# A change to a kernel

A Trainium2 kernel in raw Bass. Each change is traced through the code before it is run; then its result is given, and at the end why.

## The inputs

From the reference program:

~~~python
kernel_name = 'mk_flamingo_gated_d2_seqx_r8_b738f5'
~~~

The reference program's inputs, by name, type and shape:

~~~text
x: float32 [8, 128, 256]
ctx_2048: float32 [8, 128, 256]
mask_Bx1x2048_fk1: float32 [8, 1, 256]
g_xattn: float32 [2]
g_ffn: float32 [2]
L0_xattn_Wq: float32 [128, 128]
L0_xattn_bq: float32 [128]
L0_xattn_Wk: float32 [128, 128]
L0_xattn_bk: float32 [128]
L0_xattn_Wv: float32 [128, 128]
L0_xattn_bv: float32 [128]
L0_ffn_w1: float32 [1024, 256]
L0_ffn_b1: float32 [1024]
L0_ffn_w2: float32 [256, 1024]
L0_ffn_b2: float32 [256]
L1_ffn_router_w: float32 [256, 8]
L1_ffn_router_b: float32 [8]
L1_ffn_expert_w: float32 [8, 256, 256]
L1_ffn_expert_b: float32 [8, 256]
L1_ffn_out_w: float32 [256, 256]
L1_ffn_out_b: float32 [256]
~~~

## The kernel

This version passes the check below. Parts that the changes do not touch are left out, as marked.

~~~python
import concourse.bass as bass
import numpy as np
from concourse import mybir
from contextlib import ExitStack
def gated_cross_attention_blocks(nc, x_in, ctx_in, mask_rows, mask_cols, g_xattn, g_ffn,
                                 wq_t, bq_in, wk_t, bk_in, wv_t, bv_in,
                                 w1_t, b1_in, w2_t, b2_in,
                                 router_w, router_b, expert_w, expert_b, out_w, out_b, out):
    f32, bf16, u16, u32 = mybir.dt.float32, mybir.dt.bfloat16, mybir.dt.uint16, mybir.dt.uint32
    ALU, ACT, AX = mybir.AluOpType, mybir.ActivationFunctionType, mybir.AxisListType
    NB, T, F = x_in.shape
    P = 128
    H0, D0 = 16, T // 16
    H1, D1 = 16, F // 16
    NP = H0 // 2
    HID = w1_t.shape[1]
    HC = HID // P
    FC = F // P
    NE = router_w.shape[1]
    EPS_LN, EPS_Q = 1e-5, 1e-5
    SCALE0, SCALE1 = float(D0) ** -0.5, float(D1) ** -0.5
    ROUND = 12582912.0
    MASKED = -1e30
    NT, SLOTS = 6, 8
    NSTACK = 5
    def bf16_bits(v):
        u = int(np.float32(v).view(np.uint32))
        return (u + 0x7FFF + ((u >> 16) & 1)) >> 16
    def bf16_value(bits):
        return float(np.uint32(bits << 16).view(np.float32))
# ... lines 31 to 43 left out
    c_iota = nc.inline_tensor(np.tile(np.arange(NE, dtype=np.float32), (P, NB)), "c_iota").ap()
    qk_rows = nc.dram_tensor("qk_rows", (2, P, SLOTS, F), bf16, kind="Internal").ap()
    maxima = nc.dram_tensor("maxima", (2, 2, NP * F), bf16, kind="Internal").ap()
    mask_less_one = nc.dram_tensor("mask_less_one", (NB, F), bf16, kind="Internal").ap()
    stack = ExitStack()
    with stack:
        def sb(name, shape, dt=f32):
            return stack.enter_context(nc.sbuf_tensor(name, shape, dt))
        def sem(name):
            return stack.enter_context(nc.semaphore(name))
        PS = stack.enter_context(nc.psum_tensor("PS", [P, 8, 512], f32))
# ... lines 55 to 68 left out
        w2f = sb("w2f", [P, HC, F])
        w1q = sb("w1q", [P, FC, HID], bf16)
        w2q = sb("w2q", [P, HC, F], bf16)
        b1 = sb("b1", [P, HID])
        b2 = sb("b2", [P, F])
        rw = sb("rw", [P, FC, NE])
        rb = sb("rb", [P, NE])
        ew = [w[:, :, :].rearrange("p a b -> p (a b)").rearrange("p (e d) -> p e d", e=NE) for w in (w1f, w2f)]
        ow = sb("ow", [P, FC, F])
        ob = sb("ob", [P, F])
        g_raw = sb("g_raw", [P, 4])
# ... lines 80 to 99 left out
        hi_parts, mid_parts, lo_parts = [parts[:, n:n + 1 + 5 - 2 * n:5 - 2 * n, :] for n in range(3)]
        qst = sb("qst", [P, NSTACK, NP, F], bf16)
        kst = sb("kst", [P, NSTACK, NP, 2, F], bf16)
        vsb = sb("vsb", [P, 2, P])
        VW = 4 * (P + D0)
# ... lines 105 to 119 left out
        ozs = sb("ozs", [P, 2 * F])
        xq = sb("xq", [P, NB, FC, P], bf16)
        hs = wide[:, 0:2 * HID].rearrange("p (a h) -> p a h", a=2)
        hg = wide[:, 2 * HID:4 * HID].rearrange("p (a h) -> p a h", a=2)
        hr = sb("hr", [P, 2, HID])
        hq = sb("hq", [P, 2, HC, P], bf16)
        y_ffn = sb("y_ffn", [P, F])
        flat_k = kst[:, :, :, :, :].rearrange("p a b c d -> p (a b c d)").bitcast(f32)
        flat_q = qst[:, :, :, :].rearrange("p a b c -> p (a b c)").bitcast(f32)
        NH2 = P // D1
        KA = 3
        kz = flat_k[:, 0:2 * FC * NH2 * P].rearrange("p (a c v s) -> p a c v s", a=2, c=FC, v=NH2)
        qt = nat[:, :].rearrange("p (a c t) -> p a c t", a=2, c=FC)
        kt = rest[:, 0:F].rearrange("p (c s) -> p c s", c=FC)
        dif = flat_q[:, 0:2 * H1 * P].rearrange("p (a h s) -> p a h s", a=2, h=H1)
        pt = hs[:, :, :].rearrange("p a (h t) -> p a h t", h=NH2)
        vaug = sb("vaug", [P, 3, H1, D1 + 1])
        m1 = sb("m1", [P, 2, 2, NH2])
        rz1 = sb("rz1", [P, H1])
        xn3 = ozs[:, :].rearrange("p (a f) -> p a f", a=2)
        R0 = 320
        xt = sb("xt", [P, NB, FC, P])
        eb = hg[:, :, :].rearrange("p a b -> p (a b)")
        logits = sb("logits", [P, NB, NE])
        top = sb("top", [P, NB, 8])
        topi = sb("topi", [P, NB, 8], u32)
        topf = sb("topf", [P, NB, 8])
        p2 = sb("p2", [P, 4, NB])
        oh = sb("oh", [P, 2, NB, NE])
        gates = sb("gates", [P, NB, NE])
        hb = hr[:, 0, :].rearrange("p (a f) -> p a f", a=2)
        he = hr[:, 1, :].rearrange("p (a f) -> p a f", a=2)
        acc = sb("acc", [P, 2, F])
        acct = sb("acct", [P, 2, FC, P])
        yo = sb("yo", [P, 2, F])
        names = """ld_x ld_x2 ld_ctx ld_ctx2 ld_qk ld_v ld_mask ld_const ld_gate ld_w ld_rest
            free_stored st_mask masks_stored setup_pool setup_zero mask_ready ident_ready gate_ready tanh_ready
            zero_lower zero_upper zero_v
            wsum_done wsum_ps wscale_done w1_done w2_done w1_abs ln_x ln_mv ln_rstd ln_pool
            xn_ready qk_ps v_ps nat_ready hi_ready rest_ready mid_ready v_ready split_chain split_ready stored stacked vz_ready
            s_ps s_max m_parts m_ps m_rows m_stored m_stacked t_ps prob_ready o_ps o_read z_recip o_scaled v_evac x0_ready mv1_ready rstd1
            dve_chain
            a_round a_ps a_bf h_ps h_lin h_gelu h_scales h_round h_rps h_bf y_ps y_read x1_ready mv2 rstd2 pool_chain
            c_xn c_ps c_evac c_kz c_kza c_vaug c_s c_dif c_exp c_tps c_pt c_ops c_oread x2_ready mv3 rstd3
            d_xn d_ps d_xt d_router d_chain d_e d_gates
            e_ps e_lin e_gelu e_acc e_tps e_acct e_yps e_y e_out ld_eb""".split()
        S = {n: sem(n) for n in names}
        block = stack.enter_context(nc.Block())
        def pair(u):
            return (u % 2) * 4 + u // 2
        def both(tile):
            return tile[:, :].rearrange("p (w t) -> p w t", w=2)
        LAST = NB + 4
        QUANTISE_X = {(LAST - 2, 11): 0, (LAST - 2, 12): 1, (LAST - 1, 7): 2, (LAST - 1, 8): 3, (LAST - 1, 9): 4,
                      (LAST, 10): 5, (LAST, 11): 6, (LAST, 14): 7}
        TURN_X = {(LAST - 1, 2): 0, (LAST - 1, 3): 1, (LAST - 1, 6): 2, (LAST - 1, 7): 3,
                  (LAST, 2): 4, (LAST, 3): 5, (LAST, 4): 6, (LAST, 5): 7}
        def bcast(ap1d, n):
            return ap1d.partition_broadcast(n)
        @block.sync
        def _(sp):
            def load(name, *pairs):
                for dst, src in pairs:
                    sp.dma_start(dst, src).then_inc(S[name], 16)
            load("ld_x", (xs[:, 0, :], x_in[0]))
# ... lines 185 to 189 left out
            for w in range(2):
                sp.dma_start(qk_rows[w, :, NT:SLOTS, :].rearrange("(h d) k t -> h d (k t)", d=D0).bitcast(u16),
                             c_free[w].rearrange("d k t -> d (k t)").unsqueeze(0).broadcast_to([H0, D0, (SLOTS - NT) * F]))\
                    .then_inc(S["free_stored"], 16)
            load("ld_ctx2", (cs[:, 1:NB, :], ctx_in[1:NB].rearrange("b p f -> p b f")))
            sp.wait_ge(S["mask_ready"], 1)
            sp.dma_start(mask_less_one, mask_b[:, :]).then_inc(S["st_mask"], 16)
            sp.wait_ge(S["st_mask"], 16)
            sp.wait_ge(S["free_stored"], 32)
            def store_masks(b):
                if b:
                    sp.wait_ge(S["stacked"], 48 * b)
                sp.dma_start(qk_rows[1, :, NT, :].rearrange("(h d) t -> d h t", d=D0)[1:4],
                             mask_less_one[b:b + 1, :].unsqueeze(1).broadcast_to([3, H0, F])).then_inc(S["masks_stored"], 16)
            def store_parts(b):
                sp.wait_ge(S["split_ready"], b + 1)
                both = parts[:, :, :].rearrange("p n t -> p (n t)")
                dst = qk_rows.rearrange("w p k t -> p w (k t)")
                for n0, first, far in ((0, 3, 3), (3, 2, 4), (5, 1, 5)):
                    src = bass.AP(both.tensor, both.offset, [list(both.ap[0]), [far * F, 2], [1, first * F]])
                    sp.dma_start(dst[:, :, n0 * F:(n0 + first) * F], src).then_inc(S["stored"], 16)
            def load_stacks(b):
                sp.wait_ge(S["stored"], 48 * (b + 1))
                sp.wait_ge(S["masks_stored"], 16 * (b + 1))
                if b >= NSTACK:
                    sp.wait_ge(S["t_ps"], NP * (b - NSTACK + 1))
                z = b % NSTACK
                rows = qk_rows.rearrange("w (a e d) k t -> w (e d k) a t", a=NP, e=2)
                sp.dma_start(qst[:, z], rows[0]).then_inc(S["stacked"], 16)
                for e in range(2):
                    r = slice(64 * e, 64 * e + 64)
                    sp.dma_start(kst[r, z, :, e, :], rows[1, r]).then_inc(S["stacked"], 16)
            def store_maxima(b):
                sp.wait_ge(S["m_rows"], b + 1)
                if b:
                    sp.wait_ge(S["m_stacked"], 32 * b)
                sp.dma_start(maxima.rearrange("l e (a t) -> (l e a) t", a=NP), mrows[:, :, :].rearrange("k a t -> k (a t)"))\
                    .then_inc(S["m_stored"], 16)
            def load_maxima(b):
                sp.wait_ge(S["m_stored"], 16 * (b + 1))
                sp.wait_ge(S["s_ps"], 16 * (b + 1))
                for e in range(2):
                    sp.dma_start(qst[64 * e + NT:64 * e + SLOTS, b % NSTACK].rearrange("p a f -> p (a f)"), maxima[:, e, :])\
                        .then_inc(S["m_stacked"], 16)
            for i in range(NB + 3):
                if i < NB:
                    store_masks(i)
                    store_parts(i)
                if i >= 3:
                    store_maxima(i - 3)
                    load_maxima(i - 3)
                if i < NB:
                    load_stacks(i)
                if i == 0:
                    load("ld_const", (ident[:, :], c_ident), (src_mask[:, :, :], mask_cols),
                         (g_raw[:, 0:2], bcast(g_xattn, P)), (g_raw[:, 2:4], bcast(g_ffn, P)),
                         (causal[:, :], c_causal), (head_of[:, :], c_head), (iota_e[:, :], c_iota))
                    load("ld_v", (wv[:, :], wv_t), (bv[:, :], bcast(bv_in, P)))
                if i == 1:
                    load("ld_w", (w1f[:, :, :], w1_t.rearrange("(c p) h -> p c h", p=P)),
                         (w2f[:, :, :], w2_t.rearrange("(c p) f -> p c f", p=P)))
                if i == 2:
                    load("ld_gate", (gate_mask[:, :, :], bcast(mask_rows, P)))
                if i == 3:
                    load("ld_rest", (b1[:, :], bcast(b1_in, P)), (b2[:, :], bcast(b2_in, P)),
                         (rw[:, :, :], router_w.rearrange("(c p) e -> p c e", p=P)), (rb[:, :], bcast(router_b, P)),
                         (ow[:, :, :], out_w.rearrange("(c p) f -> p c f", p=P)), (ob[:, :], bcast(out_b, P)))
            sp.wait_ge(S["w1_done"], 3)
            sp.wait_ge(S["w2_done"], 3)
            for c in range(FC):
                sp.dma_start(ew[c], expert_w[:, c * P:(c + 1) * P, :].rearrange("e p d -> p e d"))\
                    .then_inc(S["ld_eb"], 16)
            sp.wait_ge(S["h_round"], NB)
            sp.dma_start(eb.rearrange("p (e d) -> p e d", e=NE), bcast(expert_b, P)).then_inc(S["ld_eb"], 16)
            for b in range(NB):
                sp.wait_ge(S["e_y"], b + 1)
                sp.dma_start(out[b], yo[:, b % 2, :]).then_inc(S["e_out"], 16)
                sp.wait_ge(S["e_out"], 16 * (b + 1))
        @block.gpsimd
        def _(pool):
            chain = [0]
            def link(ins):
                chain[0] += 1
                ins.then_inc(S["pool_chain"], 1)
                pool.wait_ge(S["pool_chain"], chain[0])
            link(pool.memset(power[:, :], -0.5))
            def rstd_of(n, b, ready, value, done):
                pool.wait_ge(S[ready], value)
                link(pool.tensor_scalar(var_eps[:, n, b:b + 1], mv[n][:, b, 1:2], EPS_LN, None, ALU.add))
                pool.tensor_tensor(rstd[:, n, b:b + 1], var_eps[:, n, b:b + 1], power[:, 0:1], ALU.pow)\
                    .then_inc(S[done], 1)
            for b in range(NB):
                rstd_of(0, b, "ln_mv", b + 1, "ln_rstd")
                if b < NSTACK:
                    pool.memset(kst[0:64, b, :, 1, :].bitcast(f32), 0.0).then_inc(S["zero_lower"], 1)
            pool.memset(vaug[:, :, :, :], 1.0).then_inc(S["setup_pool"], 1)
            def split(b):
                pool.wait_ge(S["hi_ready"], b + 1)
                if b:
                    pool.wait_ge(S["stored"], 48 * b)
                pool.tensor_tensor(both(rest), both(nat), hi_parts, ALU.subtract).then_inc(S["rest_ready"], 1)
                pool.wait_ge(S["mid_ready"], b + 1)
                pool.tensor_tensor(lo_parts, both(rest), mid_parts, ALU.subtract)\
                    .then_inc(S["split_ready"], 1)
            def spread_v(b):
                pool.wait_ge(S["v_evac"], b + 1)
                if b == 0:
                    pool.wait_ge(S["zero_v"], 1)
# ... lines 298 to 306 left out
                        .rearrange("p r (j y) -> p r j y", j=4)[:, :, :, 0:D0]
                    src = vsb[:, st, :].rearrange("p (j r d) -> p r j d", j=4, r=4)
                    pool.tensor_scalar(dst, src, src_mask[:, b, st:st + 1], None, ALU.mult)\
                        .then_inc(S["vz_ready"], 1)
            def attn_out(b):
                pool.wait_ge(S["z_recip"], b + 1)
                pool.tensor_tensor(attn[:, :], ozs[:, 0:F], recip_z[:, :], ALU.mult).then_inc(S["o_scaled"], 1)
                pool.wait_ge(S["o_scaled"], b + 1)
                if b == 0:
                    pool.wait_ge(S["gate_ready"], 1)
                link(pool.tensor_tensor(attn[:, :], attn[:, :], gate_mask[:, b, :], ALU.mult))
                pool.tensor_tensor(xs[:, b, :], xs[:, b, :], attn[:, :], ALU.add).then_inc(S["x0_ready"], 1)
            for i in range(NB + 6):
                if i < NB:
                    split(i)
                if i >= 6:
                    rstd_of(1, i - 6, "mv1_ready", i - 5, "rstd1")
                if 5 <= i < NB + 5:
                    attn_out(i - 5)
                if 3 <= i < NB + 3:
                    spread_v(i - 3)
            def round_hidden(b):
                pool.wait_ge(S["h_scales"], b + 1)
                if b >= 2:
                    pool.wait_ge(S["h_rps"], b - 1)
                pool.tensor_scalar(hr[:, b % 2, :], hg[:, b % 2, :], amax2[:, b, 3:4], ROUND, ALU.mult, ALU.add)\
                    .then_inc(S["h_round"], 1)
            for i in range(NB + 6):
                if i >= 6:
                    rstd_of(2, i - 6, "mv2", i - 5, "rstd2")
                if 2 <= i < NB + 2:
                    round_hidden(i - 2)
            def augment_v(b):
                if b >= 3:
                    pool.wait_ge(S["c_ops"], b - 2)
                pool.tensor_copy(vaug[:, b % 3, :, 0:D1], cs[:, b, :].rearrange("p (h d) -> p h d", h=H1))\
                    .then_inc(S["c_vaug"], 1)
            for i in range(NB + 3):
                if i < NB:
                    augment_v(i)
                if i >= 3:
                    rstd_of(3, i - 3, "mv3", i - 2, "rstd3")
        @block.scalar
        def _(act):
            act.wait_ge(S["setup_zero"], 1)
            for z in range(NSTACK):
                act.activation(kst[64:P, z, :, 0, :].bitcast(f32),
                               zero[64:P, 0:1].unsqueeze(2).broadcast_to([64, NP, F // 2]), ACT.Copy)\
                    .then_inc(S["zero_upper"], 1)
            def sum_magnitudes(w, src, scratch):
                act.wait_ge(S["ld_w"], 32)
                act.activation(scratch[:, :, :].rearrange("p a b -> p (a b)"), src[:, :, :].rearrange("p a b -> p (a b)"),
                               ACT.Abs, accum_out=wsum[:, w:w + 1]).then_inc(S["w1_abs"], 1)
# ... lines 360 to 370 left out
            def middle_parts(b):
                act.wait_ge(S["rest_ready"], b + 1)
                act.activation(mid_parts, both(rest), ACT.Copy).then_inc(S["mid_ready"], 1)
            def exps(b, u):
                n = NP * b + u
                act.wait_ge(S["t_ps"], n + 1)
                if n >= 4:
                    act.wait_ge(S["o_ps"], n // 2 * 2 - 2)
                bank = 2 + 2 * (u % 2)
                act.activation(prob[:, u % 4, :], PS[:, bank:bank + 2, :].rearrange("p a f -> p (a f)"),
                               ACT.Exp, scale=SCALE0).then_inc(S["prob_ready"], 1)
            def evac_maxima(b):
                act.wait_ge(S["m_ps"], b + 1)
                if b:
                    act.wait_ge(S["m_stored"], 16 * b)
                act.activation(mrows[:, :, :].rearrange("p a t -> p (a t)"),
                               PS[0:2 * H0, 7, 0:P].bitcast(bf16), ACT.Copy).then_inc(S["m_rows"], 1)
            def evac_v(b):
                act.wait_ge(S["v_ps"], b + 1)
                if b:
                    act.wait_ge(S["vz_ready"], 2 * b)
                act.activation(vsb[:, :, :].rearrange("p a o -> p (a o)"), PS[:, 7, 0:2 * P], ACT.Copy)\
                    .then_inc(S["v_evac"], 1)
            def evac_oz(b):
                act.wait_ge(S["o_ps"], 8 * (b + 1))
                if b:
                    act.wait_ge(S["o_scaled"], b)
                act.activation(ozs[:, :], PS[:, 6, :], ACT.Copy).then_inc(S["o_read"], 1)
            def evac_x(b):
                act.wait_ge(S["a_ps"], b + 1)
                act.activation(xq[:, b, :, :].rearrange("p c t -> p (c t)"), PS[:, 7, 0:F], ACT.Copy, bias=-ROUND)\
                    .then_inc(S["a_bf"], 1)
            for i in range(NB + 5):
                for u in range(NP):
                    if 4 <= i < NB + 4:
                        exps(i - 4, u)
                    if (i, u) in TURN_X:
                        evac_x(TURN_X[i, u])
                    if i < NB and u == 0:
                        evac_qk(i)
                    if i >= 5 and u == 1:
                        evac_oz(i - 5)
                    if i < NB and u == 2:
                        middle_parts(i)
                    if 3 <= i < NB + 3 and u == 3:
                        evac_v(i - 3)
                    if 3 <= i < NB + 3 and u == 5:
                        evac_maxima(i - 3)
                if i == 2:
                    act.wait_ge(S["ld_const"], 16 * 7)
                    act.activation(tg[:, :], g_raw[:, :], ACT.Tanh).then_inc(S["tanh_ready"], 1)
                if i == 3:
                    sum_magnitudes(0, w1f, hs)
                    sum_magnitudes(1, w2f, hg)
            def gelu(b):
                act.wait_ge(S["h_lin"], b + 1)
                if b >= 2:
                    act.wait_ge(S["h_round"], b - 1)
                act.activation(hg[:, b % 2, :], hs[:, b % 2, :], ACT.Gelu).then_inc(S["h_gelu"], 1)
            def evac_h(b):
                act.wait_ge(S["h_rps"], b + 1)
                if b >= 2:
                    act.wait_ge(S["y_ps"], b - 1)
                act.activation(hq[:, b % 2, :, :].rearrange("p c t -> p (c t)"),
                               PS[:, 2:4, :].rearrange("p a f -> p (a f)"), ACT.Copy, bias=-ROUND)\
                    .then_inc(S["h_bf"], 1)
# ... lines 437 to 460 left out
            def exp1(b, hf):
                act.wait_ge(S["c_dif"], 2 * b + hf + 1)
                d = dif[:, b % 2, hf * NH2:(hf + 1) * NH2, :].rearrange("p h s -> p (h s)")
                act.activation(d, d, ACT.Exp, scale=SCALE1).then_inc(S["c_exp"], 1)
            def evac_p(b, hf):
                n = 2 * b + hf
                act.wait_ge(S["c_tps"], n + 1)
                if n >= 2:
                    act.wait_ge(S["c_ops"], (n - 2) // 2 + 1)
                act.activation(pt[:, hf, :, :].rearrange("p h t -> p (h t)"),
                               PS[:, 4:6, :].rearrange("p a f -> p (a f)"), ACT.Copy).then_inc(S["c_pt"], 1)
            def evac_x3(b):
                act.wait_ge(S["d_ps"], b + 1)
                act.activation(xt[:, b, :, :].rearrange("p c t -> p (c t)"), PS[:, 7, 0:F], ACT.Copy)\
                    .then_inc(S["d_xt"], 1)
            for i in range(NB + 5):
# ... lines 477 to 489 left out
            def gelu_experts(n):
                act.wait_ge(S["e_lin"], n + 1)
                if n >= 2:
                    act.wait_ge(S["e_acc"], 2 * (n - 1))
                act.activation(he[:, n % 2, :], hb[:, n % 2, :], ACT.Gelu_apprx_tanh).then_inc(S["e_gelu"], 1)
            def evac_acc(b):
                act.wait_ge(S["e_tps"], b + 1)
                if b >= 2:
                    act.wait_ge(S["e_yps"], b - 1)
                act.activation(acct[:, b % 2, :, :].rearrange("p c t -> p (c t)"), PS[:, 4, 0:F], ACT.Copy)\
                    .then_inc(S["e_acct"], 1)
            for n in range(4 * NB + 3):
                if n < 4 * NB:
# ... lines 503 to 506 left out
        def _(dve):
            chain = [0]
            def link(ins):
                chain[0] += 1
                ins.then_inc(S["dve_chain"], 1)
                dve.wait_ge(S["dve_chain"], chain[0])
            def stats_of(n, b, done):
                link(dve.bn_stats(stats[:, b % 2, :], xs[:, b, :]))
                dve.bn_aggr(mv[n][:, b, :], stats[:, b % 2, :]).then_inc(S[done], 1)
            def normalise(n, b, dst):
                return dve.tensor_scalar(dst, xs[:, b, :], mv[n][:, b, 0:1], rstd[:, n, b:b + 1],
                                         ALU.subtract, ALU.mult)
            dve.memset(zero[:, :], 0.0).then_inc(S["setup_zero"], 1)
            dve.memset(ones[:, :], 1.0)
            link(dve.memset(oz[:, :], 0.0))
# ... lines 522 to 524 left out
            def norm_x(b):
                dve.wait_ge(S["ln_rstd"], b + 1)
                if b >= 2:
                    dve.wait_ge(S["qk_ps"], b - 1)
                normalise(0, b, xn[:, b % 2, :]).then_inc(S["xn_ready"], 1)
            def row_max(b, k):
                n = 16 * b + k
                dve.wait_ge(S["s_ps"], n + 1)
                if k == 0 and b:
                    dve.wait_ge(S["m_parts"], 2 * b)
                pr, tt = k // 2, k % 2
                dve.tensor_reduce(m32[:, tt, :, pr], PS[:, k % 2, :].rearrange("p (e s) -> p e s", e=2),
                                  AX.X, ALU.max, negate=True).then_inc(S["s_max"], 1)
            def split_maxima(b):
                dve.wait_ge(S["s_max"], 16 * (b + 1))
                if b:
                    dve.wait_ge(S["m_ps"], b)
                dve.tensor_copy(mparts[:, :, 0, :, :], m32[:, :, :, :]).then_inc(S["m_parts"], 1)
                dve.wait_ge(S["m_parts"], 2 * b + 1)
                dve.tensor_tensor(mparts[:, :, 1, :, :], m32[:, :, :, :], mparts[:, :, 0, :, :], ALU.subtract)\
                    .then_inc(S["m_parts"], 1)
            def recip_sums(b):
                dve.wait_ge(S["o_read"], b + 1)
                if b:
                    dve.wait_ge(S["x0_ready"], b)
                dve.reciprocal(recip_z[:, :], ozs[:, F:2 * F]).then_inc(S["z_recip"], 1)
            def stats_x0(b):
                dve.wait_ge(S["x0_ready"], b + 1)
                stats_of(1, b, "mv1_ready")
            def weight_scales():
                dve.wait_ge(S["wsum_ps"], 1)
                link(dve.tensor_scalar(wmean[:, :], PS[:, 6, 0:2], 1.0 / (HID * F), EPS_Q, ALU.mult, ALU.max))
                dve.tensor_scalar(mean127[:, :], wmean[:, :], 1.0 / 127.0, None, ALU.mult)
                dve.reciprocal(wscale[:, :], wmean[:, :]).then_inc(S["wscale_done"], 1)
                dve.wait_ge(S["wscale_done"], 1)
            def quantise_weights(w, src, dst, done, step):
# ... lines 561 to 565 left out
                elif step == 1:
                    dve.tensor_scalar(src, src, -1.0, ROUND, ALU.max, ALU.add).then_inc(S[done], 1)
                else:
                    dve.tensor_scalar(dst[:, :, :].rearrange("p a b -> p (a b)"), src, ROUND, None, ALU.subtract)\
                        .then_inc(S[done], 1)
            def scales(a, inv, w, b):
                link(dve.tensor_scalar(a[:, 1:2], a[:, 0:1], EPS_Q, None, ALU.max))
                dve.tensor_scalar(inv, a[:, 1:2], mean127[:, w:w + 1], None, ALU.mult)
                link(dve.reciprocal(a[:, 2:3], a[:, 1:2]))
                return dve.tensor_scalar(a[:, 3:4], a[:, 2:3], 127.0, None, ALU.mult)
            def quantise_x(b):
                dve.wait_ge(S["rstd1"], b + 1)
# ... lines 578 to 587 left out
            dve.wait_ge(S["ld_x"], 16)
            stats_of(0, 0, "ln_mv")
            norm_x(0)
            dve.wait_ge(S["ld_mask"], 16)
            dve.tensor_scalar(mask_b[:, :], mask_f[:, :], -1.0, None, ALU.add).then_inc(S["mask_ready"], 1)
            dve.wait_ge(S["ld_x2"], 16)
            for b in range(1, NB):
                stats_of(0, b, "ln_mv")
            dve.memset(vz[:, :, :, :], 0.0).then_inc(S["zero_v"], 1)
            for i in range(NB + 5):
                if i + 1 < NB:
                    norm_x(i + 1)
                for k in range(16):
                    if 2 <= i < NB + 2:
                        row_max(i - 2, k)
                    if k == 6 and i >= 5:
                        recip_sums(i - 5)
                    if k == 10 and 4 <= i < 7:
                        quantise_weights(0, w1f, w1q, "w1_done", i - 4)
                    if k == 10 and 7 <= i < 10:
                        quantise_weights(1, w2f, w2q, "w2_done", i - 7)
                    if (i, k) in QUANTISE_X:
                        quantise_x(QUANTISE_X[i, k])
                    if k == 13 and i >= 5:
                        stats_x0(i - 5)
                if 2 <= i < NB + 2:
                    split_maxima(i - 2)
                if i == 1:
                    dve.wait_ge(S["ld_const"], 16 * 7)
                    dve.tensor_copy(ident_b[:, :], ident[:, :]).then_inc(S["ident_ready"], 1)
                    for c in range(4):
                        dve.tensor_copy(causal_b[:, c, :], causal[:, :])
                if i == 3:
                    dve.wait_ge(S["tanh_ready"], 1)
                    dve.wait_ge(S["ld_gate"], 16)
                    dve.tensor_scalar(gate_mask[:, :, :], gate_mask[:, :, :], tg[:, 0:1], None, ALU.mult)\
                        .then_inc(S["gate_ready"], 1)
                    weight_scales()
            def hidden(b):
                dve.wait_ge(S["h_ps"], b + 1)
# ... lines 628 to 636 left out
            def hidden_scales(b):
                dve.wait_ge(S["h_gelu"], b + 1)
                link(dve.tensor_reduce(amax2[:, b, 0:1], hg[:, b % 2, :], AX.X, ALU.max, apply_absolute_value=True))
                scales(amax2[:, b, :], inv2[:, b:b + 1], 1, b).then_inc(S["h_scales"], 1)
            def ffn_out(b):
                dve.wait_ge(S["y_ps"], b + 1)
                dve.scalar_tensor_tensor(out=y_ffn[:, :], in0=PS[:, 6, 0:F], scalar=inv2[:, b:b + 1],
                                         in1=b2[:, :], op0=ALU.mult, op1=ALU.add).then_inc(S["y_read"], 1)
                dve.wait_ge(S["y_read"], b + 1)
                link(dve.scalar_tensor_tensor(out=xs[:, b, :], in0=y_ffn[:, :], scalar=tg[:, 2:3], in1=xs[:, b, :],
                                              op0=ALU.mult, op1=ALU.add))
                stats_of(2, b, "mv2")
# ... lines 649 to 655 left out
            def norm_1(b):
                dve.wait_ge(S["rstd2"], b + 1)
                if b >= 2:
                    dve.wait_ge(S["c_ps"], b - 1)
                normalise(2, b, xn[:, b % 2, :]).then_inc(S["c_xn"], 1)
            def spread_k(b):
                dve.wait_ge(S["c_evac"], 2 * (b + 1))
                if b == 0:
                    dve.wait_ge(S["t_ps"], NP * NB)
                if b >= 2:
                    dve.wait_ge(S["c_s"], 2 * (b - 1))
                for v in range(KA, NH2):
                    last = dve.tensor_scalar(kz[:, b % 2, :, v, :], kt, head_of[:, v:v + 1], None, ALU.mult)
                last.then_inc(S["c_kz"], 1)
            def less_max(b, hf):
                dve.wait_ge(S["c_s"], 2 * b + hf + 1)
                if b >= 2:
                    dve.wait_ge(S["c_tps"], 2 * (b - 2) + hf + 1)
                s = PS[:, 2 * hf:2 * hf + 2, :].rearrange("p a (h s) -> p (a h) s", h=4)
                link(dve.tensor_reduce(m1[:, b % 2, hf, :], s, AX.X, ALU.max))
                dve.tensor_tensor(dif[:, b % 2, hf * NH2:(hf + 1) * NH2, :], s,
                                  m1[:, b % 2, hf, :].unsqueeze(2).broadcast_to([P, NH2, P]), ALU.subtract)\
                    .then_inc(S["c_dif"], 1)
            def attn1_out(b):
                dve.wait_ge(S["c_ops"], b + 1)
                o = PS[:, 6, 0:H1 * (D1 + 1)].rearrange("p (h d) -> p h d", h=H1)
                link(dve.reciprocal(rz1[:, :], o[:, :, D1:D1 + 1].rearrange("p h d -> p (h d)")))
                dve.tensor_tensor(attn[:, :].rearrange("p (h d) -> p h d", h=H1), o[:, :, 0:D1],
                                  rz1[:, :].unsqueeze(2).broadcast_to([P, H1, D1]), ALU.mult).then_inc(S["c_oread"], 1)
                dve.wait_ge(S["c_oread"], b + 1)
                link(dve.scalar_tensor_tensor(out=xs[:, b, :], in0=attn[:, :], scalar=tg[:, 1:2], in1=xs[:, b, :],
                                              op0=ALU.mult, op1=ALU.add))
                stats_of(3, b, "mv3")
            def norm_3(b):
                dve.wait_ge(S["rstd3"], b + 1)
                if b >= 2:
                    dve.wait_ge(S["d_ps"], b - 1)
                normalise(3, b, xn3[:, b % 2, :]).then_inc(S["d_xn"], 1)
# ... lines 694 to 717 left out
            io = iota_e[:, :].rearrange("p (b e) -> p b e", b=NB)
            for k in range(2):
                dve.tensor_tensor(oh[:, k, :, :], io, topf[:, :, k:k + 1].broadcast_to([P, NB, NE]), ALU.is_equal)
            dve.wait_ge(S["d_e"], 1)
            link(dve.tensor_scalar(p2[:, 2, :], p2[:, 1, :], 1.0, None, ALU.add))
            link(dve.reciprocal(p2[:, 2, :], p2[:, 2, :]))
            link(dve.tensor_tensor(p2[:, 3, :], p2[:, 1, :], p2[:, 2, :], ALU.mult))
            for k in range(2):
                link(dve.tensor_tensor(oh[:, k, :, :], oh[:, k, :, :],
                                       p2[:, 2 + k, :].unsqueeze(2).broadcast_to([P, NB, NE]), ALU.mult))
            dve.tensor_tensor(gates[:, :, :], oh[:, 0, :, :], oh[:, 1, :, :], ALU.add).then_inc(S["d_gates"], 1)
            dve.wait_ge(S["d_gates"], 1)
            dve.wait_ge(S["ld_eb"], 48)
            def expert_bias(n):
                dve.wait_ge(S["e_ps"], n + 1)
                if n >= 2:
                    dve.wait_ge(S["e_gelu"], n - 1)
                c = n % 4
                dve.tensor_tensor(hb[:, n % 2, :], PS[:, n % 4, :], eb[:, 512 * c:512 * (c + 1)], ALU.add)\
                    .then_inc(S["e_lin"], 1)
            def gate_experts(n):
                dve.wait_ge(S["e_gelu"], n + 1)
                b, c = n // 4, n % 4
                for e in range(2):
                    g = gates[:, b, 2 * c + e:2 * c + e + 1]
                    h = he[:, n % 2, e * F:(e + 1) * F]
                    if c == 0 and e == 0:
                        if b >= 2:
                            dve.wait_ge(S["e_tps"], b - 1)
                        dve.tensor_scalar(acc[:, b % 2, :], h, g, None, ALU.mult).then_inc(S["e_acc"], 1)
                    else:
                        dve.wait_ge(S["e_acc"], 2 * n + e)
                        dve.scalar_tensor_tensor(out=acc[:, b % 2, :], in0=h, scalar=g, in1=acc[:, b % 2, :],
                                                 op0=ALU.mult, op1=ALU.add).then_inc(S["e_acc"], 1)
            def result(b):
                dve.wait_ge(S["e_yps"], b + 1)
                if b >= 2:
                    dve.wait_ge(S["e_out"], 16 * (b - 1))
                link(dve.tensor_tensor(yo[:, b % 2, :], PS[:, 5, 0:F], ob[:, :], ALU.add))
                dve.scalar_tensor_tensor(out=yo[:, b % 2, :], in0=yo[:, b % 2, :], scalar=tg[:, 3:4], in1=xs[:, b, :],
                                         op0=ALU.mult, op1=ALU.add).then_inc(S["e_y"], 1)
            for n in range(4 * NB + 5):
                if n < 4 * NB:
                    expert_bias(n)
                if 1 <= n <= 4 * NB:
                    gate_experts(n - 1)
                if n >= 8 and n % 4 == 0:
                    result((n - 8) // 4)
        @block.tensor
        def _(pe):
# ... lines 768 to 779 left out
            def project_v(b):
                pe.wait_ge(S["nat_ready"], 2 * min(b + 4, NB))
                if b == 0:
                    pe.wait_ge(S["ld_v"], 32)
                if b:
                    pe.wait_ge(S["m_rows"], b)
                for st in range(2):
                    mm = pe.matmul(PS[:, 7, st * P:(st + 1) * P], cs[:, b, st * P:(st + 1) * P], wv[:, :],
                                   start=True, stop=True)
                mm.then_inc(S["v_ps"], 1)
            def scores_for_max(b, k):
                n = 16 * b + k
                if k == 0:
                    pe.wait_ge(S["stacked"], 48 * (b + 1))
                    if b < NSTACK:
                        pe.wait_ge(S["zero_lower"], b + 1)
                        pe.wait_ge(S["zero_upper"], b + 1)
                if n >= 2:
                    pe.wait_ge(S["s_max"], n - 1)
                pr, tt = k // 2, k % 2
                z = b % NSTACK
                pe.matmul(PS[:, k % 2, :], qst[:, z, pr, tt * P:(tt + 1) * P],
                          kst[:, z, pr, :, :].rearrange("p e s -> p (e s)"), start=True, stop=True)\
                    .then_inc(S["s_ps"], 1)
            def turn_maxima(b):
                pe.wait_ge(S["m_parts"], 2 * (b + 1))
                pe.wait_ge(S["v_evac"], b + 1)
                if b == 0:
                    pe.wait_ge(S["ident_ready"], 1)
                for tt in range(2):
                    mm = pe.transpose(PS[0:2 * H0, 7, tt * 64:(tt + 1) * 64].bitcast(bf16),
                                      mparts[:, tt, :, :, :].rearrange("p a e k -> p (a e k)"), ident_b[:, :])
                mm.then_inc(S["m_ps"], 1)
            def scores_less_max(b, u):
                n = NP * b + u
                if u == 0:
                    pe.wait_ge(S["m_stacked"], 32 * (b + 1))
                if n >= 2:
                    pe.wait_ge(S["prob_ready"], n - 1)
                z, pr = b % NSTACK, pair(u)
                for st in range(2):
                    for e in range(2):
                        mm = pe.matmul(PS[:, 2 + 2 * (u % 2) + st, e * F:(e + 1) * F],
                                       kst[:, z, pr, e, st * P:(st + 1) * P], qst[:, z, pr, :], start=True, stop=True)
                mm.then_inc(S["t_ps"], 1)
            def weigh_values(b, g):
                r, st = g // 2, g % 2
                pe.wait_ge(S["prob_ready"], NP * b + 2 * r + 2)
                if g == 0:
                    pe.wait_ge(S["vz_ready"], 2 * (b + 1))
                    if b == 0:
                        pe.wait_ge(S["wscale_done"], 1)
                    if b:
                        pe.wait_ge(S["o_read"], b)
                for what in range(2):
                    for j in range(4):
                        w = vz[:, b % 2, st, :] if what == 0 else oz[:, :]
                        c0 = r * P + 32 * j
                        p = prob[:, (2 * r + j // 2) % 4, st * 2 * F + (j % 2) * F:st * 2 * F + (j % 2 + 1) * F]
                        mm = pe.matmul(PS[32 * j:32 * j + 32, 6, what * F:(what + 1) * F], w[:, c0:c0 + 32], p,
                                       start=(g == 0 and what == 0), stop=(g == 7), skip_group_check=True)
                mm.then_inc(S["o_ps"], 1)
            def turn_x(b):
                pe.wait_ge(S["a_round"], b + 1)
                if b == 0:
                    pe.wait_ge(S["m_rows"], NB)
                if b:
                    pe.wait_ge(S["a_bf"], b)
                for c in range(FC):
                    mm = pe.transpose(PS[:, 7, c * P:(c + 1) * P], xr[:, b % 2, c * P:(c + 1) * P], ident[:, :])
                mm.then_inc(S["a_ps"], 1)
            for i in range(NB + 5):
                for u in range(NP):
                    if u == 0 and i < NB:
                        project_qk(i)
                    if 4 <= i < NB + 4:
                        scores_less_max(i - 4, u)
                    if 2 <= i < NB + 2:
                        scores_for_max(i - 2, 2 * u)
                    if u >= 2 and 4 <= i < NB + 4:
                        weigh_values(i - 4, u - 2)
                    if u < 2 and i >= 5:
                        weigh_values(i - 5, u + 6)
                    if 2 <= i < NB + 2:
                        scores_for_max(i - 2, 2 * u + 1)
                    if u == 3 and 3 <= i < NB + 3:
                        project_v(i - 3)
                    if u == 5 and 3 <= i < NB + 3:
                        turn_maxima(i - 3)
                    if (i, u) in TURN_X:
                        turn_x(TURN_X[i, u])
                if i == 3:
                    pe.wait_ge(S["w1_abs"], 2)
                    pe.matmul(PS[:, 6, 0:2], ones[:, :], wsum[:, :], start=True, stop=True).then_inc(S["wsum_ps"], 1)
            def up(b):
                pe.wait_ge(S["a_bf"], b + 1)
                if b == 0:
                    pe.wait_ge(S["w1_done"], 3)
                    pe.wait_ge(S["s_max"], 16 * NB)
                if b == 1:
# ... lines 880 to 882 left out
                for hh in range(2):
                    for c in range(FC):
                        mm = pe.matmul(PS[:, 4 * (b % 2) + hh, :], xq[:, b, c, :], w1q[:, c, hh * 512:(hh + 1) * 512],
                                       start=(c == 0), stop=(c == FC - 1))
                mm.then_inc(S["h_ps"], 1)
            def turn_h(b):
# ... lines 889 to 914 left out
            def turn_1(b):
# ... lines 916 to 920 left out
                if b > 5:
                    pe.wait_ge(S["d_xt"], b - 5)
                for c in range(FC):
                    pe.transpose(PS[:, 7, c * P:(c + 1) * P], xn[:, b % 2, c * P:(c + 1) * P], ident[:, :])
                for c in range(FC):
                    mm = pe.transpose(PS[:, 7, F + c * P:F + (c + 1) * P], cs[:, b, c * P:(c + 1) * P], ident[:, :])
                mm.then_inc(S["c_ps"], 1)
            def scores_1(b, hf):
# ... lines 929 to 933 left out
                if b:
                    pe.wait_ge(S["c_dif"], 2 * (b - 1) + hf + 1)
                for q in range(2):
                    pe.matmul(PS[:, 2 * hf + q, :], ident_b[:, :], causal_b[:, :, :].rearrange("p a s -> p (a s)"),
# ... lines 938 to 942 left out
            def turn_p(b, hf):
                n = 2 * b + hf
                pe.wait_ge(S["c_exp"], n + 1)
                if n == 0:
                    pe.wait_ge(S["h_lin"], NB)
                if n:
                    pe.wait_ge(S["c_pt"], n)
                for h in range(NH2):
                    mm = pe.transpose(PS[:, 4 + h // 4, (h % 4) * P:(h % 4 + 1) * P], dif[:, b % 2, hf * NH2 + h, :],
                                      ident[:, :])
                mm.then_inc(S["c_tps"], 1)
            def weigh_1(b):
                pe.wait_ge(S["c_pt"], 2 * (b + 1))
                pe.wait_ge(S["c_vaug"], b + 1)
                if b == 0:
                    pe.wait_ge(S["y_read"], NB)
                if b:
                    pe.wait_ge(S["c_oread"], b)
                for h in range(H1):
                    mm = pe.matmul(PS[:, 6, h * (D1 + 1):(h + 1) * (D1 + 1)], pt[:, h // NH2, h % NH2, :],
                                   vaug[:, b % 3, h, :], start=True, stop=True)
                mm.then_inc(S["c_ops"], 1)
            def turn_3(b):
                pe.wait_ge(S["d_xn"], b + 1)
                pe.wait_ge(S["c_evac"], 2 * min(b + 6, NB))
                if b:
                    pe.wait_ge(S["d_xt"], b)
                for c in range(FC):
                    mm = pe.transpose(PS[:, 7, c * P:(c + 1) * P], xn3[:, b % 2, c * P:(c + 1) * P], ident[:, :])
                mm.then_inc(S["d_ps"], 1)
            def route(b):
                pe.wait_ge(S["d_xt"], b + 1)
                pe.wait_ge(S["c_oread"], min(b + 4, NB))
                for c in range(FC):
                    mm = pe.matmul(PS[:, 6, R0 + b * NE:R0 + (b + 1) * NE], xt[:, b, c, :], rw[:, c, :],
                                   start=(c == 0), stop=(c == FC - 1))
                if b == NB - 1:
                    mm.then_inc(S["d_router"], 1)
            for i in range(NB + 6):
                if 2 <= i < NB + 2:
                    turn_p(i - 2, 0)
                if i < NB:
                    turn_1(i)
                if 1 <= i <= NB:
                    scores_1(i - 1, 0)
                if 2 <= i < NB + 2:
                    turn_p(i - 2, 1)
                if 1 <= i <= NB:
                    scores_1(i - 1, 1)
                if 6 <= i:
                    route(i - 6)
                if 2 <= i < NB + 2:
                    weigh_1(i - 2)
                if 5 <= i < NB + 5:
                    turn_3(i - 5)
            pe.wait_ge(S["ld_eb"], 48)
            pe.wait_ge(S["c_dif"], 2 * NB)
            def experts(n):
                b, q = n // 4, n % 4
                if n >= 4:
                    pe.wait_ge(S["e_lin"], n - 3)
                for c in range(FC):
                    mm = pe.matmul(PS[:, q, :], xt[:, b, c, :], ew[c][:, 2 * q:2 * q + 2, :].rearrange("p e d -> p (e d)"),
                                   start=(c == 0), stop=(c == FC - 1))
                mm.then_inc(S["e_ps"], 1)
            def turn_acc(b):
                pe.wait_ge(S["e_acc"], 8 * (b + 1))
                if b:
                    pe.wait_ge(S["e_acct"], b)
                for c in range(FC):
                    mm = pe.transpose(PS[:, 4, c * P:(c + 1) * P], acc[:, b % 2, c * P:(c + 1) * P], ident[:, :])
                mm.then_inc(S["e_tps"], 1)
            def project_out(b):
                pe.wait_ge(S["e_acct"], b + 1)
                if b:
                    pe.wait_ge(S["e_y"], b)
                for c in range(FC):
                    mm = pe.matmul(PS[:, 5, 0:F], acct[:, b % 2, c, :], ow[:, c, :], start=(c == 0), stop=(c == FC - 1))
                mm.then_inc(S["e_yps"], 1)
            for n in range(4 * NB + 4):
                if n < 4 * NB:
                    experts(n)
                if n >= 5 and n % 4 == 1:
                    turn_acc((n - 5) // 4)
                if n >= 7 and n % 4 == 3:
                    project_out((n - 7) // 4)
def _heads_in_stack_order(n_tokens, heads):
    d = n_tokens // heads
    return [64 * jj + 32 * e + 8 * r + c for jj in range(2) for r in range(4) for e in range(2) for c in range(d)]
def kernel(**inputs):
    import concourse.bacc as _bacc
    from concourse import mybir as _mybir
    from concourse.bass_utils import run_bass_kernel_spmd as _run
    a = {k: np.asarray(v) for k, v in inputs.items()}
    NB, T, F = a["x"].shape
# ... lines 1038 to 1053 left out
    for name, v in laid.items():
        v = np.ascontiguousarray(v)
        arrays[f"in_{name}"] = v
        args.append(nc.dram_tensor(f"in_{name}", v.shape, _mybir.dt.from_np(v.dtype), kind="ExternalInput").ap())
    args.append(nc.dram_tensor("out_0", a["x"].shape, _mybir.dt.from_np(a["x"].dtype), kind="ExternalOutput").ap())
    gated_cross_attention_blocks(nc, *args)
    r = _run(nc, [arrays], core_ids=[0])
    return r.results[0]["out_0"]
~~~

## The check

Each version is built for the chip and then run in the instruction-level simulator with its race detector on. The run must end, and the outputs must be finite and agree with the reference within bounds. A version can fail by a data race, a semaphore race, a deadlock, NaN or inf, wrong values, a read of memory that it has not written, or a refusal by the build. The simulator fills memory that was never written with NaN and refuses most reads of bytes that still belong to an earlier tile. The race detector takes semaphore waits and drains, with what follows from them, as order. Queue order serves between TensorE's matmuls and transposes, except in the row-tile case below; on another engine it does not order a compute instruction's write after an earlier compute instruction's read, whatever the distance. It also counts as data races, when nothing orders them, two engines on one PSUM bank and 32-partition quadrant, reads included; two matmuls from different row tiles of one tiling mode into one bank and quadrant; and two Pool instructions in which different Q7 cores both read or both write the same 16 partitions, the cores being counted from each operand's start partition. A wait on an engine's compute instruction covers its earlier compute instructions. Most reads of SBUF or PSUM bytes last written under another tensor's name are refused, padding included.

## Change 1, to the kernel above

~~~diff
--- before.py
+++ after.py
@@ -153,7 +153,7 @@
         acct = sb("acct", [P, 2, FC, P])
         yo = sb("yo", [P, 2, F])
         names = """ld_x ld_x2 ld_ctx ld_ctx2 ld_qk ld_v ld_mask ld_const ld_gate ld_w ld_rest
-            free_stored st_mask masks_stored setup_pool setup_zero mask_ready ident_ready gate_ready tanh_ready
+            free_stored st_mask masks_stored setup_zero mask_ready ident_ready gate_ready tanh_ready
             zero_lower zero_upper zero_v
             wsum_done wsum_ps wscale_done w1_done w2_done w1_abs ln_x ln_mv ln_rstd ln_pool
             xn_ready qk_ps v_ps nat_ready hi_ready rest_ready mid_ready v_ready split_chain split_ready stored stacked vz_ready
@@ -162,13 +162,17 @@
             a_round a_ps a_bf h_ps h_lin h_gelu h_scales h_round h_rps h_bf y_ps y_read x1_ready mv2 rstd2 pool_chain
             c_xn c_ps c_evac c_kz c_kza c_vaug c_s c_dif c_exp c_tps c_pt c_ops c_oread x2_ready mv3 rstd3
             d_xn d_ps d_xt d_router d_chain d_e d_gates
-            e_ps e_lin e_gelu e_acc e_tps e_acct e_yps e_y e_out ld_eb""".split()
+            e_ps e_lin e_gelu e_acc e_tps e_acct e_yps e_y e_out ld_ew ld_eb""".split()
         S = {n: sem(n) for n in names}
         block = stack.enter_context(nc.Block())
         def pair(u):
             return (u % 2) * 4 + u // 2
         def both(tile):
             return tile[:, :].rearrange("p (w t) -> p w t", w=2)
+        def v_place(i):
+            return 0 if i == 3 else 3
+        def maxima_place(i):
+            return 1 if i == 3 else 5
         LAST = NB + 4
         QUANTISE_X = {(LAST - 2, 11): 0, (LAST - 2, 12): 1, (LAST - 1, 7): 2, (LAST - 1, 8): 3, (LAST - 1, 9): 4,
                       (LAST, 10): 5, (LAST, 11): 6, (LAST, 14): 7}
@@ -232,10 +236,13 @@
                     sp.dma_start(qst[64 * e + NT:64 * e + SLOTS, b % NSTACK].rearrange("p a f -> p (a f)"), maxima[:, e, :])\
                         .then_inc(S["m_stacked"], 16)
             for i in range(NB + 3):
+                if i == 3:
+                    store_maxima(0)
+                    load_maxima(0)
                 if i < NB:
                     store_masks(i)
                     store_parts(i)
-                if i >= 3:
+                if i > 3:
                     store_maxima(i - 3)
                     load_maxima(i - 3)
                 if i < NB:
@@ -258,7 +265,7 @@
             sp.wait_ge(S["w2_done"], 3)
             for c in range(FC):
                 sp.dma_start(ew[c], expert_w[:, c * P:(c + 1) * P, :].rearrange("e p d -> p e d"))\
-                    .then_inc(S["ld_eb"], 16)
+                    .then_inc(S["ld_ew"], 16)
             sp.wait_ge(S["h_round"], NB)
             sp.dma_start(eb.rearrange("p (e d) -> p e d", e=NE), bcast(expert_b, P)).then_inc(S["ld_eb"], 16)
             for b in range(NB):
@@ -278,11 +285,6 @@
                 link(pool.tensor_scalar(var_eps[:, n, b:b + 1], mv[n][:, b, 1:2], EPS_LN, None, ALU.add))
                 pool.tensor_tensor(rstd[:, n, b:b + 1], var_eps[:, n, b:b + 1], power[:, 0:1], ALU.pow)\
                     .then_inc(S[done], 1)
-            for b in range(NB):
-                rstd_of(0, b, "ln_mv", b + 1, "ln_rstd")
-                if b < NSTACK:
-                    pool.memset(kst[0:64, b, :, 1, :].bitcast(f32), 0.0).then_inc(S["zero_lower"], 1)
-            pool.memset(vaug[:, :, :, :], 1.0).then_inc(S["setup_pool"], 1)
             def split(b):
                 pool.wait_ge(S["hi_ready"], b + 1)
                 if b:
@@ -316,8 +318,15 @@
                     pool.wait_ge(S["gate_ready"], 1)
                 link(pool.tensor_tensor(attn[:, :], attn[:, :], gate_mask[:, b, :], ALU.mult))
                 pool.tensor_tensor(xs[:, b, :], xs[:, b, :], attn[:, :], ALU.add).then_inc(S["x0_ready"], 1)
+            for b in range(NB):
+                rstd_of(0, b, "ln_mv", b + 1, "ln_rstd")
+                if b < NSTACK:
+                    pool.memset(kst[0:64, b, :, 1, :].bitcast(f32), 0.0).then_inc(S["zero_lower"], 1)
+                if b == 0:
+                    split(0)
+            pool.memset(vaug[:, :, :, :], 1.0)
             for i in range(NB + 6):
-                if i < NB:
+                if 1 <= i < NB:
                     split(i)
                 if i >= 6:
                     rstd_of(1, i - 6, "mv1_ready", i - 5, "rstd1")
@@ -412,9 +421,9 @@
                         evac_oz(i - 5)
                     if i < NB and u == 2:
                         middle_parts(i)
-                    if 3 <= i < NB + 3 and u == 3:
+                    if 3 <= i < NB + 3 and u == v_place(i):
                         evac_v(i - 3)
-                    if 3 <= i < NB + 3 and u == 5:
+                    if 3 <= i < NB + 3 and u == maxima_place(i):
                         evac_maxima(i - 3)
                 if i == 2:
                     act.wait_ge(S["ld_const"], 16 * 7)
@@ -612,7 +621,7 @@
                         stats_x0(i - 5)
                 if 2 <= i < NB + 2:
                     split_maxima(i - 2)
-                if i == 1:
+                if i == 2:
                     dve.wait_ge(S["ld_const"], 16 * 7)
                     dve.tensor_copy(ident_b[:, :], ident[:, :]).then_inc(S["ident_ready"], 1)
                     for c in range(4):
@@ -727,7 +736,7 @@
                                        p2[:, 2 + k, :].unsqueeze(2).broadcast_to([P, NB, NE]), ALU.mult))
             dve.tensor_tensor(gates[:, :, :], oh[:, 0, :, :], oh[:, 1, :, :], ALU.add).then_inc(S["d_gates"], 1)
             dve.wait_ge(S["d_gates"], 1)
-            dve.wait_ge(S["ld_eb"], 48)
+            dve.wait_ge(S["ld_eb"], 16)
             def expert_bias(n):
                 dve.wait_ge(S["e_ps"], n + 1)
                 if n >= 2:
@@ -862,9 +871,9 @@
                         weigh_values(i - 5, u + 6)
                     if 2 <= i < NB + 2:
                         scores_for_max(i - 2, 2 * u + 1)
-                    if u == 3 and 3 <= i < NB + 3:
+                    if u == v_place(i) and 3 <= i < NB + 3:
                         project_v(i - 3)
-                    if u == 5 and 3 <= i < NB + 3:
+                    if u == maxima_place(i) and 3 <= i < NB + 3:
                         turn_maxima(i - 3)
                     if (i, u) in TURN_X:
                         turn_x(TURN_X[i, u])
@@ -978,6 +987,17 @@
                                    start=(c == 0), stop=(c == FC - 1))
                 if b == NB - 1:
                     mm.then_inc(S["d_router"], 1)
+            def experts(n):
+                b, q = n // 4, n % 4
+                if n == 0:
+                    pe.wait_ge(S["ld_ew"], 32)
+                    pe.wait_ge(S["c_dif"], 2 * NB)
+                if n >= 4:
+                    pe.wait_ge(S["e_lin"], n - 3)
+                for c in range(FC):
+                    mm = pe.matmul(PS[:, q, :], xt[:, b, c, :], ew[c][:, 2 * q:2 * q + 2, :].rearrange("p e d -> p (e d)"),
+                                   start=(c == 0), stop=(c == FC - 1))
+                mm.then_inc(S["e_ps"], 1)
             for i in range(NB + 6):
                 if 2 <= i < NB + 2:
                     turn_p(i - 2, 0)
@@ -995,16 +1015,8 @@
                     weigh_1(i - 2)
                 if 5 <= i < NB + 5:
                     turn_3(i - 5)
-            pe.wait_ge(S["ld_eb"], 48)
-            pe.wait_ge(S["c_dif"], 2 * NB)
-            def experts(n):
-                b, q = n // 4, n % 4
-                if n >= 4:
-                    pe.wait_ge(S["e_lin"], n - 3)
-                for c in range(FC):
-                    mm = pe.matmul(PS[:, q, :], xt[:, b, c, :], ew[c][:, 2 * q:2 * q + 2, :].rearrange("p e d -> p (e d)"),
-                                   start=(c == 0), stop=(c == FC - 1))
-                mm.then_inc(S["e_ps"], 1)
+                if NB + 2 <= i:
+                    experts(i - NB - 2)
             def turn_acc(b):
                 pe.wait_ge(S["e_acc"], 8 * (b + 1))
                 if b:
@@ -1020,7 +1032,7 @@
                     mm = pe.matmul(PS[:, 5, 0:F], acct[:, b % 2, c, :], ow[:, c, :], start=(c == 0), stop=(c == FC - 1))
                 mm.then_inc(S["e_yps"], 1)
             for n in range(4 * NB + 4):
-                if n < 4 * NB:
+                if 4 <= n < 4 * NB:
                     experts(n)
                 if n >= 5 and n % 4 == 1:
                     turn_acc((n - 5) // 4)
~~~

### Trace

**Step 1, the hunks.**
1. Names: `setup_pool` leaves.
2. Names: `ld_ew` arrives. `v_place` and `maxima_place` give u = 0 and 1 at i = 3, and 3 and 5 elsewhere.
3. SP: at i = 3, `store_maxima(0)` and `load_maxima(0)` move ahead of `store_masks(3)` and `store_parts(3)`.
4. SP: the two `ew` loads count on `ld_ew`; `ld_eb` keeps only the `eb` load.
5. Pool: the rstd/memset loop leaves its old place.
6. Pool: it returns after `attn_out`, with `split(0)` after the first trip; the `vaug` memset loses its increment; the main loop starts split at 1.
7. ACT: `evac_v(0)` and `evac_maxima(0)` move to u = 0 and u = 1 of i = 3.
8. DVE: the `ident_b` and `causal_b` copies move from i = 1 to the end of i = 2.
9. DVE: the `ld_eb` wait goes from 48 to 16.
10. PE: `project_v(0)` and `turn_maxima(0)` move as on ACT; bank 7.
11. PE: `experts` is defined earlier, with its waits under n == 0; `experts(0..3)` run at i = NB+2..NB+5, banks 0 to 3.
12. PE: the final loop issues experts from n = 4.

`QUANTISE_X` numbers eight batches, so NB = 8; `a=2, c=FC` over F = 256 columns gives FC = 2. Lines of `project_qk`, `evac_qk`, `spread_v`, `scores_1`, `turn_1` and others are left out and are not guessed at.

**Step 2, `setup_pool`.** No printed line waits on it. What could have needed it is `weigh_1`, which reads the ones column of `vaug`. It waits `S["c_vaug"], b + 1`, incremented by `augment_v`, a later Pool instruction than the memset. A wait on an engine's compute instruction covers its earlier compute instructions, so the memset is covered. Memset and copy both start at partition 0, so each 16-partition group is written by the same Q7 core. A wait in an unseen line would be a missing key; none is printed.

**Step 3, Pool order: can `split(0)` lock?** Pool: `rstd_of(0, 0)` waits `ln_mv` 1, gives `ln_rstd` 1; memset of `kst` slot 0; then `split(0)` waits `hi_ready` 1. DVE reaches `norm_x(0)` with `ln_rstd` 1 and gives `xn_ready` 1. PE's first call is `project_qk(0)`, and ACT's i = 0, u = 0 is `evac_qk(0)`, after zeroing that waits only `setup_zero`. So far nothing asks for `ln_rstd` 2.

The first half of `split(0)` gives `rest_ready` 1; ACT's `middle_parts(0)` at u = 2 waits for exactly that and gives `mid_ready` 1; the second half follows. Meanwhile DVE may sit in `norm_x(1)` on `ln_rstd` 2, but nothing in the printed chain of `split(0)` passes through it. SP's `mask_ready` wait needs DVE only up to `mask_b`, after `norm_x(0)`. Pool then makes trips 1 to 7. The chain is free of a cycle as printed.

**Step 4, Pool data.** `split(0)` sits between link pairs. `rest` is written, then read by the second subtraction after `mid_ready`, which ACT gives only after `rest_ready`: ordered by semaphore. `split(1)` waits `stored` 48 before touching `parts`, as b = 1 requires. The memsets of `kst[0:64, b, :, 1, :]` do not overlap `load_stacks`, which writes e = 0 on rows 0–63 and e = 1 on rows 64–127. `scores_for_max(b, 0)` still waits `zero_lower` b+1, so a later memset only delays it. Each split is issued once: 0 in the setup, 1 to 7 in the loop.

**Step 5, i = 3 on PE and ACT.** PE at u = 0: `project_qk(3)`, `scores_for_max(1, 0)` (n = 16, `s_max` 15), `scores_for_max(1, 1)` (`s_max` 16), then `project_v(0)`, which waits `nat_ready` 2·4 = 8. Is `evac_qk(3)` ahead of `evac_v(0)` on ACT? In the body `if i < NB and u == 0: evac_qk(i)` precedes the `evac_v` line, so it is. `project_v(0)` also needs `ld_v` 32, issued at SP i = 0.

PE at u = 1: scores n = 18 and 19 wait `s_max` 17 and 18, which are `row_max(1, 0)` and `(1, 1)`. Then `turn_maxima(0)` waits `m_parts` 2, `v_evac` 1 and `ident_ready` 1. ACT gave `v_evac` at u = 0 and waits at u = 1 for `m_ps` 1. `m_parts` 2 comes from `split_maxima(0)` at DVE i = 2. Bank 7 is handed on by `v_ps`, `v_evac`, `m_ps`: no two engines meet in it here.

At i = 4 the places are u = 3 and 5 again, and `project_v(1)` waits `m_rows` 1. At i = 10, the last, the order is the former one.

**Step 6, ident copies.** At i = 2, DVE finishes `row_max(0, 15)` and `split_maxima(0)`, then waits `ld_const` 112. SP issues those seven loads at its i = 0. The first printed reader of `ident_b` is `turn_maxima(0)`, which waits. `causal_b` is written just after; its reader `scores_1` follows many later PE waits on DVE, for example `s_max` 16·NB in `up(0)`, which cover it.

**Step 7, SP at i = 3: a lock through `store_maxima(0)`?** SP now holds `store_parts(3)` until `m_rows` 1. Does that need batch 3 stored? `m_rows` 1 needs `evac_qk(3)`, which can overwrite `parts` once batch 2 is stored; `store_parts(2)` was issued at SP i = 2. Its `split_ready` 3 needs `middle_parts(2)` at ACT i = 2, before. Scores of batch 1 need `stacked` 96, issued at SP i = 1. So no part of the wait lies behind SP's own block. `load_maxima(0)` waits `s_ps` 16, complete after PE i = 2, so its writes into `qst` rows 70–71 and 134–135 are…

**Step 8, correction.** For e = 0 and 1 the rows are 6–7 and 70–71. They are written after the last `scores_for_max(0, …)` read. Reader `scores_less_max(0, 0)` waits `m_stacked` 32. `store_masks(3)` afterwards waits `stacked` 144, already issued.

**Step 9, `ld_ew` and `ld_eb`.** Two loads make 32, which PE waits; one load makes 16, which DVE waits. The Trainium skill (DMA page) says only the full count means all data landed, and both waits are full counts, with nothing else counting on either semaphore in print. DVE still gets `h_round` NB through the `eb` load, so `hb` inside `hr` is written after Pool's writes there.

**Step 10, early experts.** At i = 10, `experts(0)` waits `ld_ew` 32 and `c_dif` 16. `turn_p(7, 1)` at i = 9 waited `c_exp` 16, hence `c_dif` 16 is already met: no lock. `ld_ew` needs `w1_done` and `w2_done` at 3, given in the first DVE loop. Banks 0–3 were last read by `less_max`, whose final read increments `c_dif`. `xt[:, 0]` is ready: `route(4)` at i = 10 waited `d_xt` 5. `experts(3)` at i = 13 follows `route(7)`, so `d_router` is never held behind `e_lin`.

**Step 11, handover to the final loop.** `experts(4)` reuses bank 0 and waits `e_lin` 1, from `expert_bias(0)`, whose `e_ps` 1 exists. The last, n = 31, waits `e_lin` 28. PE dropped its `eb` wait but never reads `eb`. `turn_acc` writes bank 4, last read by `evac_p`; `weigh_1(7)` waited `c_pt` 16.

**Step 12, weighing.** No fault is found in print. The riskiest new access is the early write of banks 0–3 by `experts(0..3)`, closed by `pe.wait_ge(S["c_dif"], 2 * NB)`. What remains is an unseen wait on `setup_pool` or on the old `ld_eb` count. The forecast is a pass.

Verdict before the run: it passes the check (chance of passing: 88 in 100).

### Result

The version passed the check.

## Why change 1 passed

A near version failed with a semaphore race:

~~~text
SemaphoreRace: PE (I-4626) waits for semaphore $211 ld_eb >= 32, which can be met by SP (I-232) (incremented it to 16), SP (I-233) (incremented it to 32) and also by SP (I-233) (incremented it to 32), SP (I-235) (incremented it to 48): on hardware the wait may pass after either.
~~~

From that version to this one:

~~~diff
--- before.py
+++ after.py
@@ -163,5 +163,5 @@
             c_xn c_ps c_evac c_kz c_kza c_vaug c_s c_dif c_exp c_tps c_pt c_ops c_oread x2_ready mv3 rstd3
             d_xn d_ps d_xt d_router d_chain d_e d_gates
-            e_ps e_lin e_gelu e_acc e_tps e_acct e_yps e_y e_out ld_eb""".split()
+            e_ps e_lin e_gelu e_acc e_tps e_acct e_yps e_y e_out ld_ew ld_eb""".split()
         S = {n: sem(n) for n in names}
         block = stack.enter_context(nc.Block())
@@ -266,5 +266,5 @@
             for c in range(FC):
                 sp.dma_start(ew[c], expert_w[:, c * P:(c + 1) * P, :].rearrange("e p d -> p e d"))\
-                    .then_inc(S["ld_eb"], 16)
+                    .then_inc(S["ld_ew"], 16)
             sp.wait_ge(S["h_round"], NB)
             sp.dma_start(eb.rearrange("p (e d) -> p e d", e=NE), bcast(expert_b, P)).then_inc(S["ld_eb"], 16)
@@ -737,5 +737,5 @@
             dve.tensor_tensor(gates[:, :, :], oh[:, 0, :, :], oh[:, 1, :, :], ALU.add).then_inc(S["d_gates"], 1)
             dve.wait_ge(S["d_gates"], 1)
-            dve.wait_ge(S["ld_eb"], 48)
+            dve.wait_ge(S["ld_eb"], 16)
             def expert_bias(n):
                 dve.wait_ge(S["e_ps"], n + 1)
@@ -991,5 +991,5 @@
                 b, q = n // 4, n % 4
                 if n == 0:
-                    pe.wait_ge(S["ld_eb"], 32)
+                    pe.wait_ge(S["ld_ew"], 32)
                     pe.wait_ge(S["c_dif"], 2 * NB)
                 if n >= 4:
~~~

The easiest place to break was PE's early read of the expert weights. `experts(0)` now runs inside the loop that calls `turn_3`, and of the three loads waits only for the two `ew` loads. SP issues these, then waits `h_round` and issues the `eb` load, with no wait on the `ew` loads themselves.

In the near version all three loads counted on `ld_eb`, and PE waited for 32. The message says 32 can be met by I-232 and I-233, and also by I-233 and I-235. From the code these are likely the two `ew` loads and then the `eb` load, so the wait could pass with one `ew` load not landed.

In this version `.then_inc(S["ld_ew"], 16)` gives the two weight loads a semaphore of their own: `pe.wait_ge(S["ld_ew"], 32)` is the whole count, as is DVE's `dve.wait_ge(S["ld_eb"], 16)` for the one bias load. In the kernel before the change both engines waited for 48, all three loads, so sharing was harmless there.

The deciding rule is the message's: a wait must not be met by different increments. The Trainium skill's DMA page agrees, warning that DMAs in flight on one semaphore can fill each other's count. A simulator pass settles nothing about the chip.

The trace in hindsight. Step 9 decided it: both waits are full counts, with nothing else printed counting on either semaphore. Step 12 ranked the bank reuse behind `c_dif` as riskier, but the near version broke at the counts of step 9.

Step 7 is false in "rows 70–71 and 134–135": with `64 * e + NT` and NT = 6 they are 6–7 and 70–71, as step 8 corrects. Step 1's FC = 2 is right, but its ground "`a=2, c=FC` over F = 256 columns" is not: two times two blocks of 128 make 512 columns, and the value follows from `FC = F // P`.

Step 7's "`m_rows` 1 needs `evac_qk(3)`, which can overwrite `parts` once batch 2 is stored" partly rests on left-out lines, as do the chain of step 3 and the bank 7 handover of step 5 where `project_qk` and `evac_qk` enter. The pass settles, for the simulator, the deadlock doubts of steps 3, 7 and 10, and the doubt of step 12 about an unseen wait on `setup_pool` or the old `ld_eb` count.

To carry over. When a wait is moved earlier and lowered to cover only some of the DMAs counting on a semaphore, check whether another DMA on it, not ordered behind them, could fill that count; here a separate semaphore with full-count waits kept it sound.
